# A change to a kernel

A Trainium2 kernel in raw Bass. Each change is traced through the code before it is run; then its result is given, and at the end why.

## The inputs

From the reference program:

~~~python
kernel_name = 'mk_hybrid_d1_jaxref_r8_847b2b'
~~~

The reference program's inputs, by name, type and shape:

~~~text
L0_attn_a_x: float32 [1, 1024, 256]
L0_attn_a_qkv_w: float32 [768, 256]
L0_attn_a_qkv_norm_w: float32 [256]
L0_attn_a_proj_w: float32 [256, 256]
L0_attn_a_proj_norm_w: float32 [256]
L0_attn_a_norm_w: float32 [256]
L0_attn_a_s: float32 [16]
L0_attn_b_wq: float32 [256, 256]
L0_attn_b_wk: float32 [256, 256]
L0_attn_b_wv: float32 [256, 256]
L0_attn_b_wo: float32 [256, 256]
L0_attn_b_fq1_w: float32 [16, 16]
L0_attn_b_fq1_b: float32 [16]
L0_attn_b_fq2_w: float32 [16, 16]
L0_attn_b_fq2_b: float32 [16]
L0_attn_b_fk1_w: float32 [16, 16]
L0_attn_b_fk1_b: float32 [16]
L0_attn_b_fk2_w: float32 [16, 16]
L0_attn_b_fk2_b: float32 [16]
L0_attn_b_norm_w: float32 [16]
L0_ffn_router_w: float32 [256, 8]
L0_ffn_router_b: float32 [8]
L0_ffn_expert_w: float32 [8, 256, 256]
L0_ffn_expert_b: float32 [8, 256]
L0_ffn_out_w: float32 [256, 256]
L0_ffn_out_b: float32 [256]
~~~

## The kernel

This version passes the check below. Parts that the changes do not touch are left out, as marked.

~~~python
from contextlib import ExitStack
import numpy as np
import concourse.bass as bass
from concourse import mybir
F32 = mybir.dt.float32
F32R = mybir.dt.float32r
U32 = mybir.dt.uint32
ALU = mybir.AluOpType
ACT = mybir.ActivationFunctionType
AX = mybir.AxisListType
P = 128
T = 1024
D = 256
KH = D // P
HEADS = 16
DH = D // HEADS
NT = T // P
E = 8
GROUPS = E * D // 512
SLOTS = HEADS
EPS32 = float(np.finfo(np.float32).eps)
LN_EPS = 1e-5
# ... lines 23 to 30 stand in the diff
def head_of(j, i):
    return 8 * (i // 2) + 2 * j + i % 2
def build(nc, x, cst, small, rows, wqkv, wproj, bdiag, wq, wk, wv, wo, wexp, bexp, wout, out):
    with ExitStack() as ctx:
        def sb(name, shape, dt=F32):
            return ctx.enter_context(nc.sbuf_tensor(name, shape, dt))
        def sem(name):
            return ctx.enter_context(nc.semaphore(name))
        def psum(name, shape):
            return ctx.enter_context(nc.psum_tensor(name, shape, F32))
        S = psum("S", [P, 4 * 512])
        TA = psum("TA", [P, 512])
        TF = psum("TF", [P, 512])
        EX = psum("EX", [P, 2, 512])
        xs = sb("xs", [P, NT, D])
        c = sb("c", [P, C_END])
        sm = sb("sm", [P, S_END])
        rw = sb("rw", [P, R_END])
        wqkv_f = sb("wqkv_f", [P, KH, 3 * D])
        wproj_f = sb("wproj_f", [P, KH, D])
        wqkv_t = sb("wqkv_t", [P, KH, 3 * D], F32R)
        wproj_t = sb("wproj_t", [P, KH, D], F32R)
        bd = sb("bd", [P, 4, P])
        norm2 = sb("norm2", [P, D])
        wq_n = sb("wq_n", [P, KH, D])
        wk_n = sb("wk_n", [P, KH, D])
        wv_f = sb("wv_f", [P, KH, D])
        wo_f = sb("wo_f", [P, KH, D])
        wo_s = sb("wo_s", [P, KH, D])
        wb_hi = sb("wb_hi", [P, KH, 5 * D], F32R)
        wb_lo = sb("wb_lo", [P, KH, 5 * D], F32R)
        wo_hi = sb("wo_hi", [P, KH, D], F32R)
        wo_lo = sb("wo_lo", [P, KH, D], F32R)
        we_f = sb("we_f", [P, KH, E * D])
# ... lines 65 to 79 stand in the diff
        neg_sf = sb("neg_sf", [P, KH])
        mhalf = sb("mhalf", [P, HEADS])
        decay = sb("decay", [P, SLOTS, P])
        lam_q = sb("lam_q", [P, KH, P])
        lam_k = sb("lam_k", [P, HEADS])
        lam_p = sb("lam_p", [P, KH])
# ... lines 86 to 101 left out
        pr = sb("pr", [P, SLOTS, P])
# ... lines 103 to 126 left out
        lg = sb("lg", [P, E])
        m8 = sb("m8", [P, E])
        ix = sb("ix", [P, E], U32)
        ixf = sb("ixf", [P, 2])
        dl = sb("dl", [P, 1])
        th = sb("th", [P, 1])
        g12 = sb("g12", [P, 2])
        oh = sb("oh", [P, 2, E])
# ... lines 135 to 154 stand in the diff
            sem("at_proj"), sem("at_projv"), sem("at_f"), sem("at_qk"), sem("at_v"), sem("at_turned"), sem("at_qT"), sem("at_kT"),
            sem("at_ql"), sem("at_kl"))
        at_sc, at_p, at_kv, at_ocopy, at_o, at_state, at_sbd = sem("at_sc"), sem("at_p"), sem("at_kv"), sem("at_ocopy"), sem("at_o"), sem("at_state"), sem("at_sbd")
        at_sq, at_z1, at_u1, at_u2, at_r2, at_z2, at_zT, at_zhi, at_zlo, at_y, at_x = (
            sem("at_sq"), sem("at_z1"), sem("at_u1"), sem("at_u2"), sem("at_r2"), sem("at_z2"), sem("at_zT"),
            sem("at_zhi"), sem("at_zlo"), sem("at_y"), sem("at_x"))
        f_st, f_mv, f_u, f_rs, f_xn, f_xr, f_T, f_hi, f_lo, f_lg = (
            sem("f_st"), sem("f_mv"), sem("f_u"), sem("f_rs"), sem("f_xn"), sem("f_xr"), sem("f_T"), sem("f_hi"),
            sem("f_lo"), sem("f_lg"))
        f_g, f_d, f_th, f_ex, f_gelu, f_acc, f_aT, f_ahi, f_alo, f_y, f_x = (
            sem("f_g"), sem("f_d"), sem("f_th"), sem("f_ex"), sem("f_gelu"), sem("f_acc"), sem("f_aT"), sem("f_ahi"),
            sem("f_alo"), sem("f_y"), sem("f_x"))
        passed, s_pow, s_pow2, s_sq2 = sem("passed"), sem("s_pow"), sem("s_pow2"), sem("s_sq2")
        st_out, s_norm2 = sem("st_out"), sem("s_norm2")
        ident = c[:, C_ID:C_ID + P]
# ... lines 170 to 175 stand in the diff
                eng.wait_ge(s, n)
        def steps(eng, step, between):
            step(0, "a", None, "a", False, False)
            between()
            step(1, "a", "a", "a", True, False)
            with eng.Fori(2, NT - 1) as n:
                step(n, "a", "a", "a", True, True)
            step(NT - 1, "a", "a", "b", True, True)
            step(NT, "b", "a", "b", True, True)
            with eng.Fori(NT + 1, 2 * NT - 1) as n:
                step(n, "b", "b", "b", True, True)
            step(2 * NT - 1, "b", "b", None, True, True)
            step(2 * NT, None, "b", None, True, True)
            step(2 * NT + 1, None, None, None, False, True)
        block = ctx.enter_context(nc.Block())
# ... lines 191 to 207 stand in the diff
                tile = xf[:, bass.ds(t + NT, 1), :]
                sp.wait_ge(f_x, t + NT + 1)
                sp.dma_start(to, tile).then_inc(st_out, 16)
# ... lines 211 to 216 stand in the diff
            pool.memset(sbd_a[:], 0.0)
            pool.memset(sbd_b[:], 0.0).then_inc(at_sbd, 1)
            pool.memset(be[:].bitcast(F32), 0.0).then_inc(s_fill, 1)
            pool.wait_ge(s_fill, 1)
            def start(kind, n):
                since(pool, at_v, n)
                since(pool, at_u, n + 1)
                if kind == "a":
                    pool.tensor_tensor(rs_a[:], var_a[:], mhalf[:, 0:1], ALU.pow).then_inc(s_pow, 1)
                    pool.wait_ge(s_pow, n + 1)
                    pool.tensor_tensor(rs_a[:], rs_a[:], wmean[:, 0:1], ALU.mult).then_inc(at_rs, 1)
                else:
                    pool.tensor_tensor(rs_a[:], var_a[:], mhalf[:, 0:1], ALU.pow).then_inc(at_rs, 1)
            def decayed_k(n):
                since(pool, at_qk, 2 * n + 2)
                pool.tensor_tensor(kl[:].rearrange("p (h d) -> p h d", d=DH),
                                   qk[:, D:2 * D].rearrange("p (h d) -> p h d", d=DH),
                                   lam_k[:].unsqueeze(2).to_broadcast([P, HEADS, DH]), ALU.mult).then_inc(at_kl, 1)
            def decayed_q(n):
                since(pool, at_qT, n + 1)
                pool.tensor_tensor(qTl[:], qT[:], lam_q[:], ALU.mult).then_inc(at_ql, 1)
            def products(n):
                since(pool, at_f, n - NT + 1)
                pool.tensor_tensor(qk[:, 0:D], f1[:, 0:D], f2[:, 0:D], ALU.mult).then_inc(at_qk, 1)
            def norms(kind, n):
                if kind == "a":
# ... lines 243 to 245 left out
                    pool.tensor_tensor(r2m[:], r2[:, 0:1], wmean[:, 1:2], ALU.mult).then_inc(at_r2, 1)
# ... lines 247 to 249 left out
            def own_heads(kind, n):
                since(pool, at_state, n + 1)
                state, sbd = (state_a, sbd_a) if kind == "a" else (state_b, sbd_b)
                pool.tensor_tensor(sbd[:], state[:], c[:, C_BLOCK:C_BLOCK + P].unsqueeze(1).to_broadcast([P, KH, P]),
                                   ALU.mult).then_inc(at_sbd, 1)
# ... lines 255 to 257 left out
            def biased_x(u):
                since(pool, f_x, u)
                pool.tensor_tensor(xr[:], xc[:], rw[:, R_OUTB:R_OUTB + D], ALU.add).then_inc(f_xr, 1)
            def step(n, kind, last, front, mix, tail):
                if front:
                    start(front, n + 1)
                if last:
                    root_x(n - 1)
                if kind:
# ... lines 267 to 272 stand in the diff
                    norms(kind, n)
                if front == "a":
                    decayed_q(n + 1)
                if mix:
# ... lines 277 to 317 stand in the diff
            def hi_x(u):
                since(act, f_T, u + 1)
                act.activation(x_hi[:], TF[:, D:2 * D], ACT.Copy).then_inc(f_hi, 1)
            def evac_qk(kind, n):
                since(act, at_rs, n + 1)
                if kind == "a":
                    since(act, at_proj, n + 1)
                    act.activation(qk[:, 0:D], S[:, 0:D], ACT.Copy, scale=rs_a[:, 0:1]).then_inc(at_qk, 1)
                    act.activation(qk[:, D:2 * D], S[:, D:2 * D], ACT.Copy, scale=rs_a[:, 0:1]).then_inc(at_qk, 1)
            def evac_v(kind, n):
                v0 = 2 * D if kind == "a" else 4 * D
                since(act, at_projv, n + 1)
                act.activation(v[:], S[:, v0:v0 + D], ACT.Copy, scale=rs_a[:, 0:1]).then_inc(at_v, 1)
            def evac_qT(n):
                since(act, at_turned, 2 * n + 1)
                act.activation(qT[:], S[:, 1536:1536 + D].rearrange("p (k t) -> p k t", k=KH), ACT.Copy).then_inc(at_qT, 1)
            def squares(kind, n):
                since(act, at_o, n + 1)
                if kind == "a":
                    act.activation(o_sb[:], TA[:, 0:D], ACT.Copy).then_inc(at_ocopy, 1)
                    since(act, at_ocopy, n + 1)
                    act.activation(sq[:], o_sb[:], ACT.Square, accum_out=sums[:, 0:1]).then_inc(at_sq, 1)
                else:
                    act.activation(sq[:], TA[:, 0:D], ACT.Square).then_inc(at_sq, 1)
# ... lines 342 to 344 left out
            def hi_z(n):
                since(act, at_zT, n + 1)
                act.activation(z_hi[:], TA[:, 0:D], ACT.Copy).then_inc(at_zhi, 1)
            def tanh(u):
                since(act, f_d, u + 1)
                act.activation(th[:], dl[:], ACT.Tanh, scale=0.5).then_inc(f_th, 1)
            def gelu(u, g):
                since(act, f_ex, GROUPS * u + g + 1)
                act.activation(hb[:, g, :], EX[:, g % 2, :], ACT.Gelu_apprx_tanh).then_inc(f_gelu, 1)
            def hi_a(u):
                since(act, f_aT, u + 1)
                act.activation(a_hi[:], TF[:, 0:D], ACT.Copy).then_inc(f_ahi, 1)
            def step(n, kind, last, front, mix, tail):
# ... lines 358 to 368 left out
                    evac_qk(front, n + 1)
                if mix:
                    tanh(n - 1)
# ... lines 372 to 377 stand in the diff
                    evac_qT(n + 1)
                    evac_v(front, n + 1)
                if kind == "a":
# ... lines 381 to 415 stand in the diff
                for k in range(KH):
                    last = pe.transpose(S[:, P * k:P * k + P], hn[:, P * k:P * k + P], ident)
                last.then_inc(at_hT, 1)
            def project(kind, n, part):
# ... lines 420 to 422 left out
                w_hi, w_lo, width = (wqkv_t, None, 3 * D) if kind == "a" else (wb_hi, wb_lo, 5 * D)
                passes = [(h_hi, w_hi), (h_lo, w_hi)] + ([(h_hi, w_lo)] if w_lo is not None else [])
                n0, n1, done = (0, width - D, at_proj) if part == "qk" else (width - D, width, at_projv)
                for k in range(KH):
                    for i, (h, w) in enumerate(passes):
                        for c0 in range(n0, n1, 512):
                            c1 = min(c0 + 512, n1)
                            last = pe.matmul(S[:, c0:c1], h[:, P * k:P * k + P], w[:, k, c0:c1],
                                             start=(k == 0 and i == 0), stop=(k == KH - 1 and i == len(passes) - 1))
                last.then_inc(done, 1)
            def turn_qk(n):
                since(pe, at_qk, 2 * n + 2)
                for base, m in ((1536, 0), (0, 1)):
                    for f in range(KH):
                        last = pe.transpose(S[:, base + P * f:base + P * f + P],
# ... lines 438 to 457 left out
            def state_products(kind, n):
# ... lines 459 to 464 left out
                for f in range(KH):
                    pe.matmul(TA[:, P * f:P * f + P], q[:, f, :], sbd[:, f, :], start=(f == 0), stop=False,
                              skip_group_check=True)
                for f in range(KH):
                    lhs = qk[:, D + P * f:D + P * f + P] if kind == "b" else kl[:, P * f:P * f + P]
                    last = pe.matmul(TA[:, D + P * f:D + P * f + P], lhs, v[:, P * f:P * f + P], start=False, stop=True,
                                     skip_group_check=True)
                last.then_inc(at_kv, 1)
            def heads(n, half, u=None):
# ... lines 474 to 476 left out
                for m in range(8):
                    j, i = 2 * half + m // 4, m % 4
                    h = head_of(j, i)
                    last = pe.matmul(TA[:, DH * h:DH * h + DH], pr[:, 4 * j + i, :], v[:, DH * h:DH * h + DH],
# ... lines 481 to 485 left out
            def turn_z(n):
                since(pe, at_z2, n + 1)
                for k in range(KH):
                    last = pe.transpose(TA[:, P * k:P * k + P], z2[:, P * k:P * k + P], ident)
                last.then_inc(at_zT, 1)
# ... lines 491 to 496 stand in the diff
                    for i, (z, w) in enumerate(passes):
                        last = pe.matmul(TA[:, D:2 * D], z[:, P * k:P * k + P], w[:, k, :],
                                         start=(k == 0 and i == 0), stop=(k == KH - 1 and i == len(passes) - 1))
                last.then_inc(at_y, 1)
            def turn_x(u):
                since(pe, f_xn, u + 1)
                for k in range(KH):
                    last = pe.transpose(TF[:, D + P * k:D + P * k + P], xn[:, P * k:P * k + P], ident)
                last.then_inc(f_T, 1)
            def router(u):
                since(pe, f_hi, u + 1)
                since(pe, f_lo, u + 1)
                for k in range(KH):
                    for i, (h, w) in enumerate(((x_hi, wr_hi), (x_hi, wr_lo), (x_lo, wr_hi))):
                        last = pe.matmul(TF[:, D:D + E], h[:, P * k:P * k + P], w[:, k, :],
                                         start=(k == 0 and i == 0), stop=(k == KH - 1 and i == 2))
                last.then_inc(f_lg, 1)
            def expert(u, g, m):
# ... lines 515 to 521 stand in the diff
                    last = pe.matmul(EX[:, g % 2, :], h[:, P * k:P * k + P], w[:, k, cols],
                                     start=False, stop=(m == 6))
                    if m == 6:
# ... lines 525 to 528 left out
            def turn_a(u, last_tile):
                since(pe, f_acc, E * u + E)
                if not last_tile:
                    since(pe, f_g, G_STEPS * (u + 1) + 1)
                for k in range(KH):
                    last = pe.transpose(TF[:, P * k:P * k + P], acc[:, 1, P * k:P * k + P], ident)
                last.then_inc(f_aT, 1)
            def mix_out(u):
                since(pe, f_ahi, u + 1)
                since(pe, f_alo, u + 1)
                for k in range(KH):
                    for i, (h, w) in enumerate(((a_hi, wout_hi), (a_hi, wout_lo), (a_lo, wout_hi))):
                        last = pe.matmul(TF[:, 0:D], h[:, P * k:P * k + P], w[:, k, :],
                                         start=(k == 0 and i == 0), stop=(k == KH - 1 and i == 2))
                last.then_inc(f_y, 1)
            def step(n, kind, last, front, mix, tail):
# ... lines 545 to 556 left out
                if front:
                    turn_h(n + 1)
                if kind:
# ... lines 560 to 567 stand in the diff
                    heads(n, 0, n - 1 if mix else None)
                elif mix:
                    experts(n - 1, 0)
# ... lines 571 to 575 left out
                    experts(n - 1, 1)
                if front:
                    turn_qk(n + 1)
# ... lines 579 to 626 stand in the diff
            def prep(kind, n):
                xt = tile_of(kind, n)
                dve.bn_stats(st_a[:], xt).then_inc(at_st, 1)
# ... lines 630 to 633 left out
                if kind == "a":
                    dve.tensor_scalar(var_a[:], mv_a[:, 1:2], 1.0 + EPS32, LN_EPS * EPS32, ALU.mult,
                                      ALU.add).then_inc(at_u, 1)
                    since(dve, at_hT, n)
                    dve.scalar_tensor_tensor(out=hn[:], in0=xt, scalar=mv_a[:, 0:1], in1=rw[:, R_QKVN:R_QKVN + D],
                                             op0=ALU.subtract, op1=ALU.mult).then_inc(at_h, 1)
                else:
                    dve.tensor_scalar(var_a[:], mv_a[:, 1:2], LN_EPS, None, ALU.add).then_inc(at_u, 1)
                    since(dve, at_hT, n)
                    dve.tensor_scalar(hn[:], xt, mv_a[:, 0:1], None, ALU.subtract).then_inc(at_h, 1)
            def lo_h(n):
                since(dve, at_hi, n + 1)
                dve.tensor_tensor(h_lo[:], S[:, 0:D], h_hi[:].bitcast(F32), ALU.subtract).then_inc(at_lo, 1)
            def features(n):
                since(dve, at_rs, n + 1)
                since(dve, at_proj, n + 1)
                dve.scalar_tensor_tensor(out=f1[:], in0=S[:, 0:512], scalar=rs_a[:, 0:1], in1=rw[:, R_B1:R_B1 + 512],
                                         op0=ALU.mult, op1=ALU.add)
                dve.scalar_tensor_tensor(out=f2[:], in0=S[:, 512:1024], scalar=rs_a[:, 0:1],
                                         in1=rw[:, R_B2:R_B2 + 512], op0=ALU.mult, op1=ALU.add).then_inc(at_f, 1)
                since(dve, at_f, n - NT + 1)
                dve.tensor_tensor(qk[:, D:2 * D], f1[:, D:2 * D], f2[:, D:2 * D], ALU.mult).then_inc(at_qk, 1)
            def even_odd_k(n):
                since(dve, at_turned, 2 * n + 2)
                dve.tensor_tensor(kT[:].rearrange("p e k t -> p e (k t)"),
                                  S[:, 0:D].unsqueeze(1).to_broadcast([P, 2, D]),
                                  c[:, C_EVEN:C_EVEN + 2].unsqueeze(2).to_broadcast([P, 2, D]),
                                  ALU.mult).then_inc(at_kT, 1)
            def mask(kind, n, half):
                if True:
# ... lines 664 to 666 left out
                    dve.tensor_tensor(pr[:, 8 * half:8 * half + 8, :],
                                      S[:, 1024 * half:1024 * half + 1024].rearrange("p (s t) -> p s t", t=P), m,
                                      ALU.mult).then_inc(at_p, 1)
            def outputs(kind, n):
                if kind == "a":
                    since(dve, at_ocopy, n + 1)
                    dve.tensor_tensor(z2[:], o_sb[:], norm2[:], ALU.mult).then_inc(at_z2, 1)
                else:
                    since(dve, at_sq, n + 1)
                    dve.tensor_reduce(u2[:], sq[:].rearrange("p (h d) -> p h d", d=DH), AX.X, ALU.add).then_inc(at_u1, 1)
                    since(dve, at_u1, n + 1)
                    dve.tensor_scalar(u2[:], u2[:], 1.0 / DH, HEAD_EPS / QK_SCALE ** 2, ALU.mult,
                                      ALU.add).then_inc(at_u2, 1)
            def output_scales(kind, n):
                if kind == "a":
                    dve.tensor_tensor(z1[:], o_sb[:], rw[:, R_NORM:R_NORM + D], ALU.mult).then_inc(at_z1, 1)
                    since(dve, at_sq, n + 1)
                    dve.tensor_scalar(u1[:], sums[:, 0:1], EPS32 / D, EPS32 * NORM_EPS / QK_SCALE ** 2, ALU.mult,
                                      ALU.add).then_inc(at_u1, 1)
                    since(dve, s_sq2, n + 1)
                    since(dve, at_u1, n + 1)
                    dve.scalar_tensor_tensor(out=u2[:, 0:1], in0=sums[:, 1:2], scalar=1.0 / D, in1=u1[:],
                                             op0=ALU.mult, op1=ALU.add).then_inc(at_u2, 1)
                else:
                    since(dve, at_r2, n + 1)
                    dve.tensor_tensor(z2[:].rearrange("p (h d) -> p h d", d=DH),
                                      TA[:, 0:D].rearrange("p (h d) -> p h d", d=DH),
                                      r2[:].unsqueeze(2).to_broadcast([P, HEADS, DH]), ALU.mult).then_inc(at_z2, 1)
            def add_state(kind, n):
# ... lines 696 to 703 left out
                else:
                    dve.tensor_tensor(state_b[:], state_b[:], TA[:, D:2 * D].rearrange("p (f t) -> p f t", f=KH),
                                      ALU.add).then_inc(at_state, 1)
            def lo_z(n):
                since(dve, at_zhi, n + 1)
                dve.tensor_tensor(z_lo[:], TA[:, 0:D], z_hi[:].bitcast(F32), ALU.subtract).then_inc(at_zlo, 1)
            def residual_a(kind, n):
# ... lines 711 to 713 left out
                if kind == "a":
                    since(dve, at_r2, n + 1)
                    dve.scalar_tensor_tensor(out=xc[:], in0=TA[:, D:2 * D], scalar=r2m[:, 0:1], in1=xt,
                                             op0=ALU.mult, op1=ALU.add).then_inc(at_x, 1)
                else:
                    dve.tensor_tensor(xc[:], TA[:, D:2 * D], xt, ALU.add).then_inc(at_x, 1)
            def stats_x(u):
# ... lines 721 to 726 left out
                dve.tensor_scalar(var_f[:], mv_f[:, 1:2], LN_EPS, None, ALU.add).then_inc(f_u, 1)
            def norm_x(u):
                since(dve, f_T, u)
                since(dve, f_rs, u + 1)
                dve.tensor_scalar(xn[:], xc[:], mv_f[:, 0:1], rs_f[:, 0:1], ALU.subtract, ALU.mult).then_inc(f_xn, 1)
            def lo_x(u):
                since(dve, f_hi, u + 1)
                dve.tensor_tensor(x_lo[:], TF[:, D:2 * D], x_hi[:].bitcast(F32), ALU.subtract).then_inc(f_lo, 1)
            def choose(u):
                since(dve, f_lg, u + 1)
                dve.tensor_tensor(lg[:], TF[:, D:D + E], rw[:, R_RB:R_RB + E], ALU.add).then_inc(f_g, 1)
# ... lines 738 to 741 left out
                dve.tensor_tensor(dl[:], m8[:, 0:1], m8[:, 1:2], ALU.subtract).then_inc(f_d, 1)
# ... lines 743 to 747 left out
                dve.tensor_scalar(g12[:, 1:2], th[:], -0.5, 0.5, ALU.mult, ALU.add).then_inc(f_g, 1)
                since(dve, f_g, G_STEPS * u + 5)
                for i in range(2):
                    dve.tensor_scalar(oh[:, i, :], c[:, C_IOTA:C_IOTA + E], ixf[:, i:i + 1], g12[:, i:i + 1],
                                      ALU.is_equal, ALU.mult).then_inc(f_g, 1)
                since(dve, f_g, G_STEPS * u + 7)
                dve.tensor_tensor(gates[:], oh[:, 0, :], oh[:, 1, :], ALU.add).then_inc(f_g, 1)
                since(dve, f_g, G_STEPS * u + 8)
            def combine(u, g):
                since(dve, f_gelu, GROUPS * u + g + 1)
                for e in (2 * g, 2 * g + 1):
                    h = hb[:, g, D * (e % 2):D * (e % 2) + D]
                    if e == 0:
                        since(dve, f_aT, u)
                        dve.tensor_scalar(acc[:, 0, :], h, gates[:, 0:1], None, ALU.mult).then_inc(f_acc, 1)
                    else:
                        since(dve, f_acc, E * u + e)
                        dve.scalar_tensor_tensor(out=acc[:, e % 2, :], in0=h, scalar=gates[:, e:e + 1],
                                                 in1=acc[:, (e + 1) % 2, :], op0=ALU.mult, op1=ALU.add).then_inc(f_acc, 1)
            def lo_a(u):
                since(dve, f_ahi, u + 1)
                dve.tensor_tensor(a_lo[:], TF[:, 0:D], a_hi[:].bitcast(F32), ALU.subtract).then_inc(f_alo, 1)
            def residual_f(u):
                xt = xf[:, u, :] if isinstance(u, int) else xf[:, bass.ds(u, 1), :]
                since(dve, f_xr, u + 1)
                since(dve, f_y, u + 1)
                dve.tensor_tensor(xt, TF[:, 0:D], xr[:], ALU.add).then_inc(f_x, 1)
            def step(n, kind, last, front, mix, tail):
                if front:
# ... lines 777 to 782 stand in the diff
                    residual_a(last, n - 1)
                    stats_x(n - 1)
                if tail:
# ... lines 786 to 788 left out
                if front:
                    lo_h(n + 1)
                if kind:
# ... lines 792 to 797 stand in the diff
                    combine(n - 2, 3)
                if front == "b":
                    features(n + 1)
                if mix:
                    choose(n - 1)
# ... lines 803 to 808 stand in the diff
                    even_odd_k(n + 1)
                if kind:
                    output_scales(kind, n)
                if mix:
# ... lines 813 to 852 stand in the diff
def halves(a):
    return np.ascontiguousarray(a.reshape(KH, P, -1).transpose(1, 0, 2))
def constants():
# ... lines 856 to 871 stand in the diff
    import concourse.bacc as bacc
    from concourse.bass_utils import run_bass_kernel_spmd
    a = {k: np.asarray(w) for k, w in inputs.items()}
    A, B, F = "L0_attn_a_", "L0_attn_b_", "L0_ffn_"
    small = np.zeros((P, S_END), np.float32)
    small[:, S_DECAY:S_DECAY + KH] = np.repeat(a[A + "s"], DH).reshape(KH, P).T
    small[:, S_HNORM] = np.tile(a[B + "norm_w"], P // DH)
    small[:, S_ROUTER:S_S] = halves(a[F + "router_w"]).reshape(P, KH * E)
    small[:, S_S:S_END] = a[A + "s"]
    rows = np.concatenate([
        a[A + "qkv_norm_w"], a[A + "norm_w"], a[A + "proj_norm_w"],
        np.tile(a[B + "fq1_b"], HEADS), np.tile(a[B + "fk1_b"], HEADS),
        np.tile(a[B + "fq2_b"], HEADS), np.tile(a[B + "fk2_b"], HEADS),
        a[F + "out_b"], a[F + "router_b"]])[None, :]
    bdiag = np.zeros((P, 4, P), np.float32)
    for m, name in enumerate(("fq1_w", "fk1_w", "fq2_w", "fk2_w")):
        for h in range(P // DH):
            bdiag[DH * h:DH * h + DH, m, DH * h:DH * h + DH] = a[B + name].T
    experts = a[F + "expert_w"].transpose(1, 0, 2).reshape(D, E * D)
    arrays = {
        "x": a[A + "x"], "cst": constants(), "small": small, "rows": rows,
# ... lines 893 to 899 stand in the diff
    args = [nc.dram_tensor(k, w.shape, mybir.dt.from_np(w.dtype), kind="ExternalInput").ap() for k, w in arrays.items()]
    args.append(nc.dram_tensor("out_0", (1, T, D), F32, kind="ExternalOutput").ap())
# ... lines 902 to 904 left out
~~~

## The check

Each version is built for the chip and then run in the instruction-level simulator with its race detector on. The run must end, and the outputs must be finite and agree with the reference within bounds. A version can fail by a data race, a semaphore race, a deadlock, NaN or inf, wrong values, a read of memory that it has not written, or a refusal by the build. The simulator fills memory that was never written with NaN and refuses most reads of bytes that still belong to an earlier tile. The race detector takes semaphore waits and drains, with what follows from them, as order. Queue order serves between TensorE's matmuls and transposes, except in the row-tile case below; on another engine it does not order a compute instruction's write after an earlier compute instruction's read, whatever the distance. It also counts as data races, when nothing orders them, two engines on one PSUM bank and 32-partition quadrant, reads included; two matmuls from different row tiles of one tiling mode into one bank and quadrant; and two Pool instructions in which different Q7 cores both read or both write the same 16 partitions, the cores being counted from each operand's start partition. A wait on an engine's compute instruction covers its earlier compute instructions. Most reads of SBUF or PSUM bytes last written under another tensor's name are refused, padding included.

## Change 1, to the kernel above

~~~diff
--- before.py
+++ after.py
@@ -23,8 +23,9 @@
 NORM_EPS = 1e-6
 HEAD_EPS = 1e-5
 QK_SCALE = DH ** -0.5
-C_ID, C_ONE, C_CAUSAL, C_DIFF, C_BLOCK, C_TT, C_PAIR, C_IOTA, C_EVEN, C_ODD, C_SECOND, C_REV, C_END = (
-    0, 128, 256, 384, 512, 640, 768, 896, 904, 905, 906, 907, 908)
+ROUND = 1.5 * 2.0 ** 23
+C_ID, C_DIFF, C_TT, C_CAUSAL, C_BLOCK, C_IOTA, C_EVEN, C_ODD, C_SECOND, C_REV, C_GROUP, C_END = (
+    0, 128, 256, 384, 512, 640, 648, 649, 650, 651, 652, 656)
 S_DECAY, S_HNORM, S_ROUTER, S_S, S_END = 0, 2, 3, 19, 35
 R_QKVN, R_NORM, R_PROJN, R_B1, R_B2, R_OUTB, R_RB, R_END = (
     0, 256, 512, 768, 1280, 1792, 2048, 2056)
@@ -65,15 +66,16 @@
         xf = we_f[:].rearrange("p k n -> p (k n)").rearrange("p (t d) -> p t d", d=D)
         we_hi = sb("we_hi", [P, KH, E * D], F32R)
         we_lo = sb("we_lo", [P, KH, E * D], F32R)
-        be_f = sb("be_f", [2, E * D])
-        be = sb("be", [P, E * D], F32R)
-        pair = sb("pair", [P, P], F32R)
+        ones = sb("ones", [P, P])
+        be_f = sb("be_f", [2 * GROUPS, 512])
+        be = sb("be", [P, 512], F32R)
+        pair = sb("pair", [P, GROUPS, P], F32R)
         wout_f = sb("wout_f", [P, KH, D])
         wout_hi = sb("wout_hi", [P, KH, D], F32R)
         wout_lo = sb("wout_lo", [P, KH, D], F32R)
         wr_hi = sb("wr_hi", [P, KH, E], F32R)
         wr_lo = sb("wr_lo", [P, KH, E], F32R)
-        absum = sb("absum", [P, 2])
+        absum = sb("absum", [P, KH + 1])
         wmean = sb("wmean", [P, 2])
         wscale = sb("wscale", [P, 2])
         neg_s = sb("neg_s", [P, HEADS])
@@ -135,20 +137,19 @@
         gates = sb("gates", [P, E])
         hb = sb("hb", [P, GROUPS, 512])
         acc = sb("acc", [P, 2, D])
-        tern_tmp = pr[:].rearrange("p s t -> p (s t)")[:, 0:KH * 3 * D]
-        tern_lt = hb[:].rearrange("p g n -> p (g n)")[:, 0:KH * 3 * D]
-        tern2 = wo_s[:].rearrange("p k n -> p (k n)")
+        tern = hb[:].rearrange("p g n -> p (g n)")[:, 0:KH * 3 * D]
+        tern2 = acc[:].rearrange("p g n -> p (g n)")[:, 0:KH * D]
         a_hi = sb("a_hi", [P, D], F32R)
         a_lo = sb("a_lo", [P, D], F32R)
         ld_c, ld_sm, ld_rows, ld_x0, ld_x = sem("ld_c"), sem("ld_sm"), sem("ld_rows"), sem("ld_x0"), sem("ld_x")
         ld_norms = sem("ld_norms")
         ld_wqkv, ld_wproj, ld_b, ld_e, ld_be, ld_wout = (
             sem("ld_wqkv"), sem("ld_wproj"), sem("ld_b"), sem("ld_e"), sem("ld_be"), sem("ld_wout"))
-        s_abs, s_sum, s_mean, s_scaled, s_lt, s_tern = (
-            sem("s_abs"), sem("s_sum"), sem("s_mean"), sem("s_scaled"), sem("s_lt"), sem("s_tern"))
+        s_abs, s_sum, s_mean, s_round, s_tern = sem("s_abs"), sem("s_sum"), sem("s_mean"), sem("s_round"), sem("s_tern")
         s_neg, s_exp, s_decay, s_fill = sem("s_neg"), sem("s_exp"), sem("s_decay"), sem("s_fill")
         s_fold, s_bhi, s_blo, s_wos = sem("s_fold"), sem("s_bhi"), sem("s_blo"), sem("s_wos")
-        s_ehi, s_elo, s_be = sem("s_ehi"), sem("s_elo"), sem("s_be")
+        s_ehi, s_elo, s_be, s_mhi, s_mlo = sem("s_ehi"), sem("s_elo"), sem("s_be"), sem("s_mhi"), sem("s_mlo")
+        s_ones = sem("s_ones")
         at_st, at_mv, at_u, at_rs, at_h, at_hT, at_hi, at_lo = (
             sem("at_st"), sem("at_mv"), sem("at_u"), sem("at_rs"), sem("at_h"), sem("at_hT"), sem("at_hi"), sem("at_lo"))
         at_proj, at_projv, at_f, at_qk, at_v, at_turned, at_qT, at_kT, at_ql, at_kl = (
@@ -170,6 +171,8 @@
         causal = c[:, C_CAUSAL:C_CAUSAL + P]
         out_t = out[0].rearrange("(t p) d -> t p d", p=P)
         x_t = x[0].rearrange("(t p) d -> p t d", p=P)
+        def at(n, k):
+            return isinstance(n, int) and n == k
         G_STEPS = 8
         def since(eng, s, n):
             if not isinstance(n, int) or n > 0:
@@ -191,17 +194,20 @@
         @block.sync
         def _(sp):
             sp.dma_start(sm[:], small).then_inc(ld_sm, 16)
-            sp.dma_start(c[:], cst).then_inc(ld_c, 16)
-            sp.dma_start(wqkv_f[:], wqkv).then_inc(ld_wqkv, 16)
+            for k in range(KH):
+                sp.dma_start(wqkv_f[:, k, :], wqkv[:, k, :]).then_inc(ld_wqkv, 16)
             sp.dma_start(xs[:, 0, :], x_t[:, 0, :]).then_inc(ld_x0, 16)
             sp.dma_start(rw[:, 0:R_B1], rows[:, 0:R_B1].to_broadcast([P, R_B1])).then_inc(ld_norms, 16)
+            sp.dma_start(c[:], cst).then_inc(ld_c, 16)
             sp.dma_start(wproj_f[:], wproj).then_inc(ld_wproj, 16)
+            for to, w in ((bd, bdiag), (wq_n, wq), (wk_n, wk)):
+                sp.dma_start(to[:], w).then_inc(ld_b, 16)
             sp.dma_start(xs[:, 1:NT, :], x_t[:, 1:NT, :]).then_inc(ld_x, 16)
             sp.dma_start(we_f[:], wexp).then_inc(ld_e, 16)
             sp.dma_start(be_f[:], bexp).then_inc(ld_be, 16)
             sp.dma_start(wout_f[:], wout).then_inc(ld_wout, 16)
             sp.dma_start(rw[:, R_B1:R_END], rows[:, R_B1:R_END].to_broadcast([P, R_END - R_B1])).then_inc(ld_rows, 16)
-            for to, w in ((bd, bdiag), (wq_n, wq), (wk_n, wk), (wv_f, wv), (wo_f, wo)):
+            for to, w in ((wv_f, wv), (wo_f, wo)):
                 sp.dma_start(to[:], w).then_inc(ld_b, 16)
             with sp.Fori(0, NT) as t:
                 to = out_t[bass.ds(t, 1)]
@@ -211,6 +217,7 @@
             sp.wait_ge(st_out, 16 * NT)
         @block.gpsimd
         def _(pool):
+            pool.memset(ones[:], 1.0).then_inc(s_ones, 1)
             pool.memset(mhalf[:], -0.5)
             pool.memset(state_a[:], 0.0)
             pool.memset(state_b[:], 0.0)
@@ -267,6 +274,10 @@
                     own_heads(kind, n)
                 if front == "a":
                     decayed_k(n + 1)
+                if at(n, 0):
+                    pool.wait_ge(s_ehi, 2)
+                    pool.tensor_tensor(we_lo[:, 1, :], we_f[:, 1, :], we_hi[:, 1, :].bitcast(F32),
+                                       ALU.subtract).then_inc(s_elo, 1)
                 if front == "b":
                     products(n + 1)
                 if kind:
@@ -277,41 +288,35 @@
                     biased_x(n - 1)
             def between():
                 pool.wait_ge(ld_rows, 16)
-                pool.wait_ge(s_ehi, 1)
-                pool.tensor_tensor(we_lo[:, 1, :], we_f[:, 1, :], we_hi[:, 1, :].bitcast(F32),
-                                   ALU.subtract).then_inc(s_elo, 1)
+            pool.wait_ge(s_mean, 1)
+            start("a", 0)
             pool.wait_ge(ld_norms, 16)
-            pool.wait_ge(ld_c, 16)
-            pool.wait_ge(s_exp, 1)
-            pool.wait_ge(s_mean, 1)
             pool.tensor_tensor(norm2[:], rw[:, R_NORM:R_NORM + D], rw[:, R_PROJN:R_PROJN + D],
                                ALU.mult).then_inc(s_norm2, 1)
-            start("a", 0)
+            pool.wait_ge(s_exp, 1)
+            pool.wait_ge(ld_c, 16)
             decayed_k(0)
             decayed_q(0)
+            pool.wait_ge(s_exp, 3)
+            pool.tensor_tensor(decay[:, 8:16, :], decay[:, 8:16, :], causal.unsqueeze(1).to_broadcast([P, 8, P]),
+                               ALU.mult).then_inc(s_decay, 1)
             pool.wait_ge(s_mean, 2)
             steps(pool, step, between)
         @block.scalar
         def _(act):
             act.wait_ge(ld_c, 16)
             act.wait_ge(s_neg, 2)
-            for j in range(4):
+            act.activation(lam_k[:], neg_s[:], ACT.Exp, scale=c[:, C_REV:C_REV + 1])
+            for k in range(KH):
+                act.activation(lam_q[:, k, :], c[:, C_TT:C_TT + P], ACT.Exp, scale=neg_sf[:, k:k + 1])
+            act.activation(lam_p[:], neg_sf[:], ACT.Exp, scale=float(P)).then_inc(s_exp, 1)
+            def decays(j):
                 for i in range(4):
                     h = head_of(j, i)
-                    act.activation(decay[:, 4 * j + i, :], c[:, C_DIFF:C_DIFF + P], ACT.Exp,
-                                   scale=neg_s[:, h:h + 1])
-            for k in range(KH):
-                act.activation(lam_q[:, k, :], c[:, C_TT:C_TT + P], ACT.Exp, scale=neg_sf[:, k:k + 1])
-            act.activation(lam_p[:], neg_sf[:], ACT.Exp, scale=float(P))
-            act.activation(lam_k[:], neg_s[:], ACT.Exp, scale=c[:, C_REV:C_REV + 1]).then_inc(s_exp, 1)
-            act.wait_ge(s_mean, 1)
-            act.preload_act_table(ACT.Gelu_apprx_tanh)
-            act.activation(tern_tmp, wqkv_f[:].rearrange("p k n -> p (k n)"), ACT.Copy,
-                           scale=wscale[:, 0:1]).then_inc(s_scaled, 1)
-            def second_ternary():
-                act.wait_ge(s_mean, 2)
-                act.activation(tern2, wproj_f[:].rearrange("p k n -> p (k n)"), ACT.Copy,
-                               scale=wscale[:, 1:2]).then_inc(s_scaled, 1)
+                    last = act.activation(decay[:, 4 * j + i, :], c[:, C_DIFF:C_DIFF + P], ACT.Exp,
+                                          scale=neg_s[:, h:h + 1])
+                if j % 2 == 1:
+                    last.then_inc(s_exp, 1)
             def hi_h(n):
                 since(act, at_hT, n + 1)
                 act.activation(h_hi[:], S[:, 0:D], ACT.Copy).then_inc(at_hi, 1)
@@ -372,6 +377,15 @@
                     gelu(n - 1, 0)
                 if tail:
                     hi_a(n - 2)
+                if at(n, 0):
+                    act.wait_ge(ld_e, 16)
+                    for k in range(KH):
+                        act.activation(we_hi[:, k, :], we_f[:, k, :], ACT.Copy).then_inc(s_ehi, 1)
+                if at(n, 1):
+                    act.wait_ge(ld_b, 16 * 5)
+                    act.activation(wb_hi[:, :, 4 * D:5 * D], wv_f[:], ACT.Copy)
+                    act.wait_ge(s_wos, 1)
+                    act.activation(wo_hi[:], wo_s[:], ACT.Copy).then_inc(s_bhi, 1)
                 if kind:
                     squares(kind, n)
                 if front:
@@ -381,35 +395,41 @@
                     squares_z(n)
                 if mix:
                     gelu(n - 1, 1)
+            def folded_hi(k):
+                act.wait_ge(s_fold, k + 1)
+                act.activation(wb_hi[:, k, 0:4 * D], EX[:].rearrange("p g n -> p (g n)"), ACT.Copy).then_inc(s_bhi, 1)
             def between():
-                act.activation(wr_hi[:], sm[:, S_ROUTER:S_ROUTER + KH * E].rearrange("p (k e) -> p k e", k=KH), ACT.Copy)
-                act.activation(pair[:], c[:, C_PAIR:C_PAIR + P], ACT.Copy)
+                folded_hi(1)
                 act.wait_ge(ld_be, 16)
                 act.wait_ge(s_fill, 1)
-                act.activation(be[0:2, :], be_f[:], ACT.Copy).then_inc(s_be, 1)
+                act.activation(be[0:2 * GROUPS, :], be_f[:], ACT.Copy).then_inc(s_be, 1)
+                act.activation(wr_hi[:], sm[:, S_ROUTER:S_ROUTER + KH * E].rearrange("p (k e) -> p k e", k=KH), ACT.Copy)
+                act.wait_ge(s_ones, 1)
+                for g in range(GROUPS):
+                    act.activation(pair[:, g, :], ones[:], ACT.Copy, scale=c[:, C_GROUP + g:C_GROUP + g + 1])
                 act.wait_ge(ld_wout, 16)
-                act.activation(wout_hi[:], wout_f[:], ACT.Copy)
-                act.wait_ge(ld_b, 16 * 5)
-                act.activation(wb_hi[:, :, 4 * D:5 * D], wv_f[:], ACT.Copy)
-                act.wait_ge(s_fold, 1)
-                act.activation(wb_hi[:, :, 0:4 * D], S[:].rearrange("p (k n) -> p k n", k=KH), ACT.Copy)
-                act.wait_ge(s_wos, 1)
-                act.activation(wo_hi[:], wo_s[:], ACT.Copy).then_inc(s_bhi, 1)
-            act.wait_ge(ld_wproj, 16)
-            second_ternary()
+                act.activation(wout_hi[:], wout_f[:], ACT.Copy).then_inc(s_mhi, 1)
+            decays(0)
             hi_h(0)
+            decays(1)
             evac_qk("a", 0)
             evac_v("a", 0)
             evac_qT(0)
-            act.wait_ge(ld_e, 16)
-            act.activation(we_hi[:], we_f[:], ACT.Copy).then_inc(s_ehi, 1)
+            decays(2)
+            decays(3)
+            act.preload_act_table(ACT.Gelu_apprx_tanh)
+            folded_hi(0)
             steps(act, step, between)
         @block.tensor
         def _(pe):
-            pe.wait_ge(ld_c, 16)
-            for m in range(2):
-                pe.wait_ge(s_abs, m + 1)
-                pe.matmul((TA, TF)[m][:, 0:1], c[:, C_ONE:C_ONE + P], absum[:, m:m + 1], start=True, stop=True).then_inc(s_sum, 1)
+            pe.wait_ge(s_ones, 1)
+            def sum_magnitudes(m):
+                halves = range(KH) if m == 0 else (KH,)
+                for i in halves:
+                    pe.wait_ge(s_abs, i + 1)
+                    last = pe.matmul((TA, TF)[m][:, 0:1], ones[:], absum[:, i:i + 1], start=(i == halves[0]),
+                                     stop=(i == halves[-1]))
+                last.then_inc(s_sum, 1)
             def turn_h(n):
                 since(pe, at_h, n + 1)
                 since(pe, at_p, 2 * n - 1)
@@ -491,6 +511,8 @@
             def project_out(kind, n):
                 since(pe, at_zhi, n + 1)
                 since(pe, at_zlo, n + 1)
+                if at(n, 0):
+                    pe.wait_ge(s_tern, 2)
                 w_hi, w_lo = (wproj_t, None) if kind == "a" else (wo_hi, wo_lo)
                 passes = [(z_hi, w_hi), (z_lo, w_hi)] + ([(z_hi, w_lo)] if w_lo is not None else [])
                 for k in range(KH):
@@ -515,7 +537,7 @@
                 cols = slice(512 * g, 512 * g + 512)
                 if m == 0:
                     since(pe, f_gelu, GROUPS * u + g - 1)
-                    pe.matmul(EX[:, g % 2, :], pair[:], be[:, cols], start=True, stop=False)
+                    pe.matmul(EX[:, g % 2, :], pair[:, g, :], be[:], start=True, stop=False)
                 else:
                     k, i = (m - 1) // 3, (m - 1) % 3
                     h, w = ((x_hi, we_hi), (x_hi, we_lo), (x_lo, we_hi))[i]
@@ -560,8 +582,19 @@
                     state_products(kind, n)
                 if mix:
                     turn_x(n - 1)
+                if at(n, NT - 1):
+                    pe.wait_ge(s_bhi, 3)
+                    pe.wait_ge(s_blo, 3)
                 if front:
                     project(front, n + 1, "qk")
+                if at(n, 1):
+                    pe.wait_ge(s_bhi, 2)
+                    pe.wait_ge(s_blo, 2)
+                    pe.wait_ge(s_mhi, 1)
+                    pe.wait_ge(s_mlo, 1)
+                    pe.wait_ge(s_be, 2)
+                    pe.wait_ge(s_elo, 2)
+                    pe.wait_ge(s_ehi, 2)
                 if mix:
                     router(n - 1)
                 if kind:
@@ -579,48 +612,49 @@
                     project(front, n + 1, "v")
                 if tail:
                     mix_out(n - 2)
+            def fold(k):
+                for m, w in enumerate((wq_n, wk_n, wq_n, wk_n)):
+                    for f in range(KH):
+                        last = pe.matmul(EX[:, m // 2, D * (m % 2) + P * f:D * (m % 2) + P * f + P],
+                                         w[:, f, P * k:P * k + P], bd[:, m, :], start=True, stop=True)
+                last.then_inc(s_fold, 1)
             def between():
-                pe.wait_ge(ld_b, 16 * 5)
-                since(pe, at_qT, 2)
-                since(pe, at_v, 2)
-                since(pe, at_kT, 2)
-                for k in range(KH):
-                    for m, w in enumerate((wq_n, wk_n, wq_n, wk_n)):
-                        for f in range(KH):
-                            last = pe.matmul(S[:, 1024 * k + D * m + P * f:1024 * k + D * m + P * f + P],
-                                             w[:, f, P * k:P * k + P], bd[:, m, :], start=True, stop=True)
-                last.then_inc(s_fold, 1)
+                pe.wait_ge(s_bhi, 1)
                 pe.wait_ge(s_blo, 1)
-                pe.wait_ge(s_bhi, 1)
-                pe.wait_ge(s_elo, 2)
-                pe.wait_ge(s_be, 2)
+                fold(1)
+            sum_magnitudes(0)
+            pe.wait_ge(ld_c, 16)
+            turn_h(0)
             pe.wait_ge(s_tern, 1)
-            turn_h(0)
             project("a", 0, "qk")
             project("a", 0, "v")
+            sum_magnitudes(1)
             turn_qk(0)
-            pe.wait_ge(s_tern, 2)
+            pe.wait_ge(ld_b, 16 * 3)
+            fold(0)
             steps(pe, step, between)
         @block.vector
         def _(dve):
             dve.wait_ge(ld_sm, 16)
             dve.tensor_scalar(neg_s[:], sm[:, S_S:S_S + HEADS], -1.0, None, ALU.mult).then_inc(s_neg, 1)
             dve.tensor_scalar(neg_sf[:], sm[:, S_DECAY:S_DECAY + KH], -1.0, None, ALU.mult).then_inc(s_neg, 1)
-            def mean_magnitude(m, loaded, w, count):
-                dve.wait_ge(loaded, 16)
-                dve.tensor_reduce(absum[:, m:m + 1], w[:].rearrange("p k n -> p (k n)"), AX.X, ALU.add,
-                                  apply_absolute_value=True).then_inc(s_abs, 1)
+            def magnitudes(i, w):
+                dve.tensor_reduce(absum[:, i:i + 1], w, AX.X, ALU.add, apply_absolute_value=True).then_inc(s_abs, 1)
+            def mean_magnitude(m, count):
                 dve.wait_ge(s_sum, m + 1)
                 dve.tensor_scalar(wmean[:, m:m + 1], (TA, TF)[m][:, 0:1], 1.0 / count, 1e-5, ALU.mult,
-                                  ALU.max).then_inc(s_lt, 1)
-                dve.wait_ge(s_lt, 2 * m + 1)
+                                  ALU.max).then_inc(s_round, 1)
+                dve.wait_ge(s_round, 3 * m + 1)
                 dve.reciprocal(wscale[:, m:m + 1], wmean[:, m:m + 1]).then_inc(s_mean, 1)
-            def ternary(m, src, width, dst):
-                dve.wait_ge(s_scaled, m + 1)
-                dve.tensor_scalar(tern_lt[:, 0:width], src, -0.5, None, ALU.is_lt).then_inc(s_lt, 1)
-                dve.wait_ge(s_lt, 2 * m + 2)
-                dve.scalar_tensor_tensor(out=dst, in0=src, scalar=0.5, in1=tern_lt[:, 0:width], op0=ALU.is_gt,
-                                         op1=ALU.subtract).then_inc(s_tern, 1)
+                dve.wait_ge(s_mean, m + 1)
+            def ternary(m, src, tmp, dst):
+                dve.tensor_scalar(tmp, src, wscale[:, m:m + 1], ROUND, ALU.mult, ALU.add).then_inc(s_round, 1)
+                if m == 0:
+                    lo_h(0)
+                dve.wait_ge(s_round, 3 * m + 2)
+                dve.tensor_scalar(tmp, tmp, ROUND - 1.0, ROUND + 1.0, ALU.max, ALU.min).then_inc(s_round, 1)
+                dve.wait_ge(s_round, 3 * m + 3)
+                dve.tensor_scalar(dst, tmp, ROUND, None, ALU.subtract).then_inc(s_tern, 1)
             def tile_of(kind, n):
                 src, slot = (xs, n) if kind == "a" else (xf, n - NT)
                 return src[:, slot, :] if isinstance(slot, int) else src[:, bass.ds(slot, 1), :]
@@ -777,6 +811,8 @@
                     prep(front, n + 1)
                 if last:
                     lo_z(n - 1)
+                if at(n, 0):
+                    dve.wait_ge(s_decay, 1)
                 if kind:
                     mask(kind, n, 0)
                 if last:
@@ -792,6 +828,8 @@
                     add_state(kind, n)
                 if mix:
                     lo_x(n - 1)
+                if at(n, 0):
+                    dve.wait_ge(s_decay, 2)
                 if kind:
                     mask(kind, n, 1)
                 if tail:
@@ -803,6 +841,15 @@
                     combine(n - 1, 0)
                 if tail:
                     lo_a(n - 2)
+                if at(n, 0):
+                    dve.wait_ge(s_ehi, 1)
+                    dve.tensor_tensor(we_lo[:, 0, :], we_f[:, 0, :], we_hi[:, 0, :].bitcast(F32),
+                                      ALU.subtract).then_inc(s_elo, 1)
+                if at(n, 1):
+                    dve.wait_ge(s_bhi, 3)
+                    dve.tensor_tensor(wb_lo[:, :, 4 * D:5 * D], wv_f[:], wb_hi[:, :, 4 * D:5 * D].bitcast(F32),
+                                      ALU.subtract)
+                    dve.tensor_tensor(wo_lo[:], wo_s[:], wo_hi[:].bitcast(F32), ALU.subtract).then_inc(s_blo, 1)
                 if kind:
                     outputs(kind, n)
                 if front:
@@ -813,40 +860,40 @@
                     combine(n - 1, 1)
                 if tail:
                     residual_f(n - 2)
+            def folded_lo(k):
+                dve.wait_ge(s_bhi, k + 1)
+                dve.tensor_tensor(wb_lo[:, k, 0:4 * D], EX[:].rearrange("p g n -> p (g n)"),
+                                  wb_hi[:, k, 0:4 * D].bitcast(F32), ALU.subtract).then_inc(s_blo, 1)
             def between():
-                dve.wait_ge(s_ehi, 1)
-                dve.tensor_tensor(we_lo[:, 0, :], we_f[:, 0, :], we_hi[:, 0, :].bitcast(F32),
-                                  ALU.subtract).then_inc(s_elo, 1)
+                folded_lo(1)
+                dve.wait_ge(s_be, 1)
+                dve.scalar_tensor_tensor(out=be[0:2 * GROUPS, :], in0=be[0:2 * GROUPS, :].bitcast(F32),
+                                         scalar=c[0:2 * GROUPS, C_SECOND:C_SECOND + 1], in1=be_f[:], op0=ALU.mult,
+                                         op1=ALU.add).then_inc(s_be, 1)
+                dve.wait_ge(s_mhi, 1)
+                dve.tensor_tensor(wr_lo[:], sm[:, S_ROUTER:S_ROUTER + KH * E].rearrange("p (k e) -> p k e", k=KH),
+                                  wr_hi[:].bitcast(F32), ALU.subtract)
+                dve.tensor_tensor(wout_lo[:], wout_f[:], wout_hi[:].bitcast(F32), ALU.subtract).then_inc(s_mlo, 1)
                 dve.wait_ge(ld_b, 16 * 5)
                 dve.tensor_scalar(wo_s[:], wo_f[:], sm[:, S_HNORM:S_HNORM + 1], None, ALU.mult).then_inc(s_wos, 1)
-                dve.wait_ge(s_be, 1)
-                dve.scalar_tensor_tensor(out=be[0:2, :], in0=be[0:2, :].bitcast(F32),
-                                         scalar=c[0:2, C_SECOND:C_SECOND + 1], in1=be_f[:], op0=ALU.mult,
-                                         op1=ALU.add).then_inc(s_be, 1)
-                dve.wait_ge(s_bhi, 1)
-                dve.tensor_tensor(wr_lo[:], sm[:, S_ROUTER:S_ROUTER + KH * E].rearrange("p (k e) -> p k e", k=KH),
-                                  wr_hi[:].bitcast(F32), ALU.subtract)
-                dve.tensor_tensor(wout_lo[:], wout_f[:], wout_hi[:].bitcast(F32), ALU.subtract)
-                dve.tensor_tensor(wb_lo[:, :, 4 * D:5 * D], wv_f[:], wb_hi[:, :, 4 * D:5 * D].bitcast(F32),
-                                  ALU.subtract)
-                dve.tensor_tensor(wb_lo[:, :, 0:4 * D], S[:].rearrange("p (k n) -> p k n", k=KH),
-                                  wb_hi[:, :, 0:4 * D].bitcast(F32), ALU.subtract)
-                dve.wait_ge(s_wos, 1)
-                dve.tensor_tensor(wo_lo[:], wo_s[:], wo_hi[:].bitcast(F32), ALU.subtract).then_inc(s_blo, 1)
                 dve.wait_ge(ld_rows, 16)
-            mean_magnitude(0, ld_wqkv, wqkv_f, 3 * D * D)
+            for k in range(KH):
+                dve.wait_ge(ld_wqkv, 16 * k + 16)
+                magnitudes(k, wqkv_f[:, k, :])
             dve.wait_ge(ld_x0, 16)
             dve.wait_ge(ld_norms, 16)
             prep("a", 0)
-            ternary(0, tern_tmp, KH * 3 * D, wqkv_t[:].rearrange("p k n -> p (k n)"))
-            mean_magnitude(1, ld_wproj, wproj_f, D * D)
-            lo_h(0)
-            ternary(1, tern2, KH * D, wproj_t[:].rearrange("p k n -> p (k n)"))
+            mean_magnitude(0, 3 * D * D)
+            ternary(0, wqkv_f[:].rearrange("p k n -> p (k n)"), tern, wqkv_t[:].rearrange("p k n -> p (k n)"))
+            dve.wait_ge(ld_wproj, 16)
+            magnitudes(KH, wproj_f[:].rearrange("p k n -> p (k n)"))
             even_odd_k(0)
-            dve.wait_ge(s_exp, 1)
-            dve.tensor_tensor(decay[:], decay[:], causal.unsqueeze(1).to_broadcast([P, SLOTS, P]),
+            dve.wait_ge(s_exp, 2)
+            dve.tensor_tensor(decay[:, 0:8, :], decay[:, 0:8, :], causal.unsqueeze(1).to_broadcast([P, 8, P]),
                               ALU.mult).then_inc(s_decay, 1)
-            dve.wait_ge(s_decay, 1)
+            mean_magnitude(1, D * D)
+            ternary(1, wproj_f[:].rearrange("p k n -> p (k n)"), tern2, wproj_t[:].rearrange("p k n -> p (k n)"))
+            folded_lo(0)
             dve.wait_ge(s_norm2, 1)
             dve.wait_ge(ld_x, 16)
             steps(dve, step, between)
@@ -856,16 +903,16 @@
     p, t = np.arange(P)[:, None], np.arange(P)[None, :]
     a = np.zeros((P, C_END), np.float32)
     a[:, C_ID:C_ID + P] = p == t
-    a[:, C_ONE:C_ONE + P] = 1
     a[:, C_CAUSAL:C_CAUSAL + P] = p <= t
     a[:, C_DIFF:C_DIFF + P] = np.maximum(t - p, 0)
     a[:, C_BLOCK:C_BLOCK + P] = p // DH == t // DH
     a[:, C_TT:C_TT + P] = t
-    a[0:2, C_PAIR:C_PAIR + P] = 1
+    for g in range(GROUPS):
+        a[2 * g:2 * g + 2, C_GROUP + g] = 1
     a[:, C_IOTA:C_IOTA + E] = np.arange(E)
     a[:, C_EVEN:C_EVEN + 1] = p // DH % 2 == 0
     a[:, C_ODD:C_ODD + 1] = p // DH % 2 == 1
-    a[1, C_SECOND] = -1
+    a[1:2 * GROUPS:2, C_SECOND] = -1
     a[:, C_REV:C_REV + 1] = P - p
     return a
 def kernel(**inputs):
@@ -893,7 +940,7 @@
         "wqkv": halves(a[A + "qkv_w"].T), "wproj": halves(a[A + "proj_w"].T), "bdiag": bdiag,
         "wq": halves(a[B + "wq"]), "wk": halves(a[B + "wk"]), "wv": halves(a[B + "wv"].T),
         "wo": halves(a[B + "wo"].T), "wexp": halves(experts),
-        "bexp": np.repeat(a[F + "expert_b"].reshape(1, E * D), 2, axis=0), "wout": halves(a[F + "out_w"]),
+        "bexp": np.repeat(a[F + "expert_b"].reshape(GROUPS, 512), 2, axis=0), "wout": halves(a[F + "out_w"]),
     }
     arrays = {f"in_{k}": np.ascontiguousarray(w) for k, w in arrays.items()}
     nc = bacc.Bacc("TRN2", target_bir_lowering=False, num_devices=1)
~~~

### Trace

1. Hunks in order.
- Constants: `ROUND` is added. The columns are repacked so that C_GROUP is 652..655 and C_END is 656.
- Buffers: `ones` is new. `be` becomes [P,512], `be_f` [8,512], `pair` [P,4,P], `absum` [P,3].
- Views and semaphores: `tern` is a view of hb and `tern2` of acc. s_round, s_mhi, s_mlo and s_ones are new.
- `at(n,k)`: true only for Python integers.
- SP: wqkv_f arrives as two DMAs on ld_wqkv. The five ld_b DMAs are split three early and two late.
- Pool: memsets ones, does its half of we_lo at n=0, and multiplies decay[:,8:16] by causal with `s_decay` +1.
- ACT: `decays(j)`, `folded_hi`, and late we_hi and wo_hi.
- PE: `sum_magnitudes`, `fold(k)` into EX, and gate waits at n=0, 1, NT-1.
- DVE: rounding ternary, `folded_lo`, and decay[:,0:8] multiplied by causal with `s_decay` +1.
- Host: constants and `bexp` follow.

2. Constants and bias. GROUPS is 8*256/512 = 4. `bexp` repeats each of 4 rows twice, giving 8 rows. C_SECOND is -1 on rows 1, 3, 5, 7, so even rows of `be` become the rounded bias and odd rows the remainder. `pair[:, g, :]` is one on rows 2g and 2g+1 only. Rows 8..127 of `be` hold Pool's zeros, and ACT's copy follows `act.wait_ge(s_fill, 1)`. DVE's in-place update follows `s_be` 1, and PE waits `s_be` 2. The product is the bias of group g, so the values are right.

3. Ternary arithmetic. x*wscale + 1.5*2^23, stored as fp32, rounds to an integer. The clamp to ROUND±1 and the subtraction give -1, 0 or 1, and a half rounds to even, hence 0, which matches the old strict comparisons. s_round for m=0 runs 1, 2, 3 and for m=1 runs 4, 5, 6, against waits 3m+1, 3m+2, 3m+3. Every increment comes from DVE, so these waits are exact.

4. Do the aliases collide? `tern` needs 1536 of hb's 2048 columns, `tern2` 512 of acc's 512. Gelu writes hb only after f_ex, which PE raises in step 1 behind its waits for s_tern 1 and 2 (`if at(n, 0): pe.wait_ge(s_tern, 2)` in project_out). DVE's first combine waits f_gelu, so acc is covered too.

5. Is there a startup cycle? DVE runs magnitudes 0 and 1, prep, then waits s_sum 1. PE's `sum_magnitudes(0)` needs s_abs 1 and 2, then transposes h. ACT does decays(0) and `hi_h(0)`. DVE's `lo_h(0)` sits inside ternary 0 and needs at_hi 1, which depends on nothing later in DVE. PE then projects and needs s_abs 3, which DVE raises before `even_odd_k(0)`. That in turn needs turn_qk(0), which needs ACT's evac_qk, whose at_rs comes from Pool after s_mean 1. The chain runs forward without a loop.

6. PSUM. The first sum is in TA and the second in TF. DVE's read of TA precedes s_tern 1, which PE waits for before its later TA writes; its read of TF precedes s_tern 2. `project` writes S bank 0 after s_tern 1, and that DVE increment comes after `lo_h(0)`, so its read is covered, and ACT's through at_hi. For EX, fold(0) raises s_fold 1, ACT reads and raises s_bhi 1, DVE reads and raises s_blo 1, then PE waits both before fold(1). Experts begin behind s_bhi 2 and s_blo 2 at n=1. No bank conflict appears.

7. Late weights. s_bhi counts 1, 2, 3 on ACT only, and s_blo 1, 2, 3 on DVE only. The block b project waits for 3 of each at n = NT-1. s_elo is raised by both Pool and DVE but waited for only at its total 2. The first xf write, residual_f(0), follows f_y 1, behind PE's s_elo and s_ehi waits, so the overlay on we_f holds.

8. wqkv DMAs. SP issues, with no wait between, `sp.dma_start(wqkv_f[:, k, :], ...).then_inc(ld_wqkv, 16)` for k=0 and 1. DVE runs `dve.wait_ge(ld_wqkv, 16 * k + 16)`, hence 16 first, and then reads half 0. Can 16 be reached without DMA 0 complete? The Trainium skill (DMA page) says a DMA's engines finish independently, that completion is not FIFO per issuing engine, and that with two DMAs in flight on one semaphore a wait for the first's count can be filled by the second's increments. Eight engines of DMA 0 plus eight of DMA 1 make 16 with half 0 only partly landed. Nothing else orders that read: s_neg, ld_sm and program order give nothing about ld_wqkv. The wait for 32 at k=1 is the total and is sound, but it comes after the k=0 reduction was issued.

9. ld_b. PE's new `pe.wait_ge(ld_b, 16 * 3)` precedes fold(0), while five DMAs raise ld_b, all unguarded. The wv and wo loads come later on the queue, but their increments may count towards 48 before bd, wq_n or wk_n has landed. The old code waited only for 80, the total, which no subset can meet. This is the same fault a second time.

10. s_decay. DVE waits `s_decay` 1 before mask half 0, while both DVE's and Pool's multiplications raise it unordered. For the data, DVE's own s_round waits after its multiplication cover decay[:,0:8], and the wait for 2 covers Pool's half. The wait for 1 is harmless for the bytes.

11. Weighing. Arithmetic, shapes, PSUM and progress hold on the printed lines. The first fault met is DVE's wait for 16 on ld_wqkv, satisfiable by a mix of two unordered DMAs; ld_b at 48 follows. The ambiguous wait itself is a semaphore race, and the unordered read behind it would be its data-side face. The forecast is a semaphore race. The remaining doubt is whether the checker treats DMAs of one queue as completing in order.

Verdict before the run: it fails with a semaphore race (chance of passing: 12 in 100).

### Result

The version failed with a semaphore race.

~~~text
SemaphoreRace: DVE (I-1635) waits for semaphore $106 ld_wqkv >= 16, which can be met by SP (I-53) (incremented it to 16) and also by SP (I-54) (incremented it to 32): on hardware the wait may pass after either.
~~~

## Trying a fix

Step 8 found it: DVE (I-1635) waits for `ld_wqkv` >= 16, while SP's I-53 and I-54 both raise it. Step 9 names the same slip on `ld_b` at 48, and step 10 takes up `s_decay` at 1. Each of these waits gets a semaphore that only its own producers raise.

~~~diff
--- before.py
+++ after.py
@@ -144,4 +144,5 @@
         ld_c, ld_sm, ld_rows, ld_x0, ld_x = sem("ld_c"), sem("ld_sm"), sem("ld_rows"), sem("ld_x0"), sem("ld_x")
         ld_norms = sem("ld_norms")
+        ld_wqkv1, ld_vo, s_decay2 = sem("ld_wqkv1"), sem("ld_vo"), sem("s_decay2")
         ld_wqkv, ld_wproj, ld_b, ld_e, ld_be, ld_wout = (
             sem("ld_wqkv"), sem("ld_wproj"), sem("ld_b"), sem("ld_e"), sem("ld_be"), sem("ld_wout"))
@@ -196,5 +197,5 @@
             sp.dma_start(sm[:], small).then_inc(ld_sm, 16)
             for k in range(KH):
-                sp.dma_start(wqkv_f[:, k, :], wqkv[:, k, :]).then_inc(ld_wqkv, 16)
+                sp.dma_start(wqkv_f[:, k, :], wqkv[:, k, :]).then_inc((ld_wqkv, ld_wqkv1)[k], 16)
             sp.dma_start(xs[:, 0, :], x_t[:, 0, :]).then_inc(ld_x0, 16)
             sp.dma_start(rw[:, 0:R_B1], rows[:, 0:R_B1].to_broadcast([P, R_B1])).then_inc(ld_norms, 16)
@@ -209,5 +210,5 @@
             sp.dma_start(rw[:, R_B1:R_END], rows[:, R_B1:R_END].to_broadcast([P, R_END - R_B1])).then_inc(ld_rows, 16)
             for to, w in ((wv_f, wv), (wo_f, wo)):
-                sp.dma_start(to[:], w).then_inc(ld_b, 16)
+                sp.dma_start(to[:], w).then_inc(ld_vo, 16)
             with sp.Fori(0, NT) as t:
                 to = out_t[bass.ds(t, 1)]
@@ -300,5 +301,5 @@
             pool.wait_ge(s_exp, 3)
             pool.tensor_tensor(decay[:, 8:16, :], decay[:, 8:16, :], causal.unsqueeze(1).to_broadcast([P, 8, P]),
-                               ALU.mult).then_inc(s_decay, 1)
+                               ALU.mult).then_inc(s_decay2, 1)
             pool.wait_ge(s_mean, 2)
             steps(pool, step, between)
@@ -383,5 +384,5 @@
                         act.activation(we_hi[:, k, :], we_f[:, k, :], ACT.Copy).then_inc(s_ehi, 1)
                 if at(n, 1):
-                    act.wait_ge(ld_b, 16 * 5)
+                    act.wait_ge(ld_vo, 16 * 2)
                     act.activation(wb_hi[:, :, 4 * D:5 * D], wv_f[:], ACT.Copy)
                     act.wait_ge(s_wos, 1)
@@ -830,5 +831,5 @@
                     lo_x(n - 1)
                 if at(n, 0):
-                    dve.wait_ge(s_decay, 2)
+                    dve.wait_ge(s_decay2, 1)
                 if kind:
                     mask(kind, n, 1)
@@ -875,9 +876,9 @@
                                   wr_hi[:].bitcast(F32), ALU.subtract)
                 dve.tensor_tensor(wout_lo[:], wout_f[:], wout_hi[:].bitcast(F32), ALU.subtract).then_inc(s_mlo, 1)
-                dve.wait_ge(ld_b, 16 * 5)
+                dve.wait_ge(ld_vo, 16 * 2)
                 dve.tensor_scalar(wo_s[:], wo_f[:], sm[:, S_HNORM:S_HNORM + 1], None, ALU.mult).then_inc(s_wos, 1)
                 dve.wait_ge(ld_rows, 16)
             for k in range(KH):
-                dve.wait_ge(ld_wqkv, 16 * k + 16)
+                dve.wait_ge((ld_wqkv, ld_wqkv1)[k], 16)
                 magnitudes(k, wqkv_f[:, k, :])
             dve.wait_ge(ld_x0, 16)
~~~

Each half of `wqkv_f` now has its own semaphore. `ld_b` totals 48 and `ld_vo` totals 32, so both waits are for totals. `s_decay` is raised by DVE alone and `s_decay2` by Pool alone. ACT and DVE read only `wv_f` and `wo_f` behind the renamed wait, so nothing they need is dropped. Three more semaphores are allocated. The remaining risk is a second fault in the rearranged start, or a left-out line that waits on a renamed count. Chance of passing: 82 in 100.

The patched version passed the check.

The pass confirms that the eight edits together remove the reported race and show no further fault; the patched version was not run on a chip. It cures the fault: each early wait keeps its early place and is met only by its own producers, at the cost of three more semaphores. The `ld_b` and `s_decay` edits were not tested alone. The forecast's risk of a left-out line waiting on a renamed count did not show.

## Why change 1 failed

The deciding rule is the one that step 8 takes from the Trainium skill's DMA page: a partial count on a semaphore that two DMAs in flight share does not tell which of them has landed. Before the change one DMA raised `ld_wqkv`, once, to 16, so the wait was for the total. A chip could be harmed too: half 0 may be read partly stale, giving a wrong `wmean` and ternary weights (not run).

The trace in hindsight. The forecast was right, and step 8 decided it. Step 4's order of `f_ex` behind `project_out` in PE's step 1 rests partly on left-out step lines. The doubt in step 11 is settled: the checker does not take the two SP DMAs as completing in order. The patched version does not have the other ambiguous wait: `ld_b` keeps the three early loads and its wait for 48 is now the total, and `ld_vo` takes the two late ones and is waited for at 32; `s_decay` is left to DVE with `s_decay2` for Pool. Whether the failing version's 48 on `ld_b` and 1 on `s_decay` would have been reported was not run.

To carry over. When one load is split into several DMAs, or one wait into an early and a late one, check every increment that a wait on the shared semaphore does not count: it is safe when ordered after the wait, or after the increments that the wait counts. Where neither holds, the wait may be ambiguous: add that order, wait for the total, or give the early part a semaphore of its own.
